# Filler matmuls on the tensor engine at start-up, before the first scores and at the end of layer 0's attention

A Trainium2 kernel in raw Bass, reviewed for correctness before it was run.

## The reference

~~~python
import numpy as np
import jax
import jax.numpy as jnp
def _softmax(x, axis=-1):
    return jax.nn.softmax(x, axis=axis)
def _gelu(x):
    return jax.nn.gelu(x, approximate=True)
def _silu(x):
    return jax.nn.silu(x)
def _sigmoid(x):
    return jax.nn.sigmoid(x)
def _layernorm(x, axis=-1, eps=1e-05):
    m = jnp.mean(x, axis=axis, keepdims=True)
    v = jnp.var(x, axis=axis, keepdims=True)
    return (x - m) / jnp.sqrt(v + eps)
def _scatter_add(tgt, idx, src, axis=0):
    return tgt.at[idx].add(src)
def _segment_sum(src, seg, n):
    return jax.ops.segment_sum(src, seg, n)
kernel_name = 'mk_flamingo_gated_d2_seqx_r8_8f7188'
def setup_inputs(seed: int=0):
    np.random.seed(seed)
    _w = jnp.asarray
    def _rec_inputs():
        import jax
        import jax.numpy as jnp
        _rk = jax.random.key(seed)
        x = 7.22e-05 + 1 * jax.random.normal(jax.random.fold_in(_rk, 1), (16, 128, 128), jnp.float32)
        _lenS = 128 - jax.random.randint(jax.random.fold_in(_rk, 7), (16,), 0, max(1, 128 // 4) + 1, jnp.int32)
        _lenS2 = 120 - jax.random.randint(jax.random.fold_in(_rk, 8), (16,), 0, max(1, 120 // 4) + 1, jnp.int32)
        _ctx_1024P = jax.random.normal(jax.random.fold_in(_rk, 11), (16, 16, 128), jnp.float32)
        _ctx_1024c = jax.random.dirichlet(jax.random.fold_in(_rk, 511), 0.3 * jnp.ones((16,), jnp.float32), (16, 120))
        _ctx_1024t = jnp.einsum('bsk,bkd->bsd', _ctx_1024c, _ctx_1024P)
        _ctx_1024t = _ctx_1024t * jax.lax.rsqrt(jnp.mean(jnp.square(_ctx_1024t)) + 1e-12) * 0.953939
        ctx_1024 = 4.13588e-05 + 0.999923 * (_ctx_1024t + 0.3 * jax.random.normal(jax.random.fold_in(_rk, 611), (16, 120, 128), jnp.float32))
        _validS = jnp.arange(128)[None, :] < _lenS[:, None]
        _validS2 = jnp.arange(120)[None, :] < _lenS2[:, None]
        _causal = jnp.tril(jnp.ones((128, 128), dtype=bool))
        mask_Bx1xSxS2_bk1 = jnp.broadcast_to(_validS2[:, None, None, :], (16, 1, 128, 120))
        _g = jax.random.normal(jax.random.fold_in(_rk, 9001), (2, 2), jnp.float32)
        _g = jnp.sign(_g) * jnp.maximum(jnp.abs(_g), 1.0) + (_g == 0) * 1.0
        g_xattn = _g[0]
        g_ffn = _g[1]
        return (x, ctx_1024, mask_Bx1xSxS2_bk1, g_xattn, g_ffn)
    x, ctx_1024, mask_Bx1xSxS2_bk1, g_xattn, g_ffn = _rec_inputs()
    def _L0_xattn_setup():
        import jax, jax.numpy as jnp
        import numpy as np
        B, S, D, H = (4, 256, 128, 16)
        HD = D // H
        key = jax.random.key(seed)
        ks = jax.random.split(key, 12)
        scale = 1.0 / np.sqrt(D)
        inp = {'queries': jax.random.normal(ks[0], (B, S, D), jnp.float32), 'keys': jax.random.normal(ks[1], (B, S, D), jnp.float32), 'values': jax.random.normal(ks[2], (B, S, D), jnp.float32), 'mask': jax.random.randint(ks[3], (B, 1, S, S), 0, 2).astype(bool), 'Wq': jax.random.normal(ks[4], (D, D), jnp.float32) * scale, 'bq': jnp.zeros((D,), jnp.float32), 'Wk': jax.random.normal(ks[5], (D, D), jnp.float32) * scale, 'bk': jnp.zeros((D,), jnp.float32), 'Wv': jax.random.normal(ks[6], (D, D), jnp.float32) * scale, 'bv': jnp.zeros((D,), jnp.float32), 'Wo': jax.random.normal(ks[7], (D, D), jnp.float32) * scale, 'bo': jnp.zeros((D,), jnp.float32)}
        return inp
    _L0_xattn_all = _L0_xattn_setup()
    _L0_xattn_in = {k: v for k, v in _L0_xattn_all.items() if k in ('Wq', 'bq', 'Wk', 'bk', 'Wv', 'bv', 'Wo', 'bo')}
    del _L0_xattn_all
    def _L0_ffn_setup():
        import jax, jax.numpy as jnp
        import numpy as np
        B, S, D, E, H, K = (4, 256, 128, 8, 64, 2)
        key = jax.random.key(seed)
        ks = jax.random.split(key, 11)
        sc = 0.02
        return {'x': jax.random.normal(ks[0], (B, S, D), dtype=jnp.float32), 'gate_W': jax.random.normal(ks[1], (D, E), dtype=jnp.float32) * sc, 'W1': jax.random.normal(ks[2], (E, D, H), dtype=jnp.float32) * sc, 'b1': jnp.zeros((E, H), dtype=jnp.float32), 'W2': jax.random.normal(ks[3], (E, H, D), dtype=jnp.float32) * sc, 'b2': jnp.zeros((E, D), dtype=jnp.float32), 'Ws1': jax.random.normal(ks[4], (D, H), dtype=jnp.float32) * sc, 'bs1': jnp.zeros((H,), dtype=jnp.float32), 'Ws2': jax.random.normal(ks[5], (H, D), dtype=jnp.float32) * sc, 'bs2': jnp.zeros((D,), dtype=jnp.float32), 'route_scale': jnp.ones((), dtype=jnp.float32)}
    _L0_ffn_all = _L0_ffn_setup()
    _L0_ffn_in = {k: v for k, v in _L0_ffn_all.items() if k in ('gate_W', 'W1', 'b1', 'W2', 'b2', 'Ws1', 'bs1', 'Ws2', 'bs2', 'route_scale')}
    del _L0_ffn_all
    def _L1_xattn_setup():
        import jax, jax.numpy as jnp
        import numpy as np
        MODEL_DIM = 128
        HEADS = 16
        HEAD_DIM = MODEL_DIM // HEADS
        OUT_DIM = 128
        B, S = (2, 256)
        def _split_heads(x):
            b, s, _ = x.shape
            return x.reshape(b, s, HEADS, HEAD_DIM).transpose(0, 2, 1, 3)
        key = jax.random.key(seed)
        ks = jax.random.split(key, 10)
        scale = 1.0 / np.sqrt(MODEL_DIM)
        return {'query': jax.random.normal(ks[0], (B, S, MODEL_DIM), dtype=jnp.float32), 'bank': jax.random.normal(ks[1], (B, S, MODEL_DIM), dtype=jnp.float32), 'Wq': jax.random.normal(ks[2], (MODEL_DIM, MODEL_DIM), dtype=jnp.float32) * scale, 'bq': jnp.zeros((MODEL_DIM,), dtype=jnp.float32), 'Wk': jax.random.normal(ks[3], (MODEL_DIM, MODEL_DIM), dtype=jnp.float32) * scale, 'bk': jnp.zeros((MODEL_DIM,), dtype=jnp.float32), 'Wv': jax.random.normal(ks[4], (MODEL_DIM, MODEL_DIM), dtype=jnp.float32) * scale, 'bv': jnp.zeros((MODEL_DIM,), dtype=jnp.float32), 'Wo': jax.random.normal(ks[5], (OUT_DIM, MODEL_DIM), dtype=jnp.float32) * scale, 'bo': jnp.zeros((OUT_DIM,), dtype=jnp.float32)}
    _L1_xattn_all = _L1_xattn_setup()
    _L1_xattn_in = {k: v for k, v in _L1_xattn_all.items() if k in ('Wq', 'bq', 'Wk', 'bk', 'Wv', 'bv', 'Wo', 'bo')}
    del _L1_xattn_all
    def _L1_ffn_setup():
        import jax, jax.numpy as jnp
        import numpy as np
        DIM = 128
        def _reference_tuple_inner(x, W_r, W_k, W_v, mu_r, mu_k):
            B, T, C = x.shape
            x_prev = jnp.concatenate([jnp.zeros((B, 1, C), x.dtype), x[:, :-1, :]], axis=1)
            xr = mu_r * x + (1.0 - mu_r) * x_prev
            xk = mu_k * x + (1.0 - mu_k) * x_prev
            r = jax.nn.sigmoid(jnp.einsum('btc,dc->btd', xr, W_r))
            k = jnp.einsum('btc,dc->btd', xk, W_k)
            k_act = jnp.square(jax.nn.relu(k))
            out = r * jnp.einsum('btc,dc->btd', k_act, W_v)
            new_state = x[:, -1, :]
            return (out, new_state)
        key = jax.random.key(seed)
        ks = jax.random.split(key, 6)
        B, T, C = (8, 256, DIM)
        x = jax.random.normal(ks[0], (B, T, C), dtype=jnp.float32)
        s = 1.0 / np.sqrt(C)
        W_r = jax.random.uniform(ks[1], (C, C), jnp.float32, -s, s)
        W_k = jax.random.uniform(ks[2], (C, C), jnp.float32, -s, s)
        W_v = jax.random.uniform(ks[3], (C, C), jnp.float32, -s, s)
        mu_r = jax.random.uniform(ks[4], (C,), jnp.float32)
        mu_k = jax.random.uniform(ks[5], (C,), jnp.float32)
        return {'x': x, 'W_r': W_r, 'W_k': W_k, 'W_v': W_v, 'mu_r': mu_r, 'mu_k': mu_k}
    _L1_ffn_all = _L1_ffn_setup()
    _L1_ffn_in = {k: v for k, v in _L1_ffn_all.items() if k in ('W_r', 'W_k', 'W_v', 'mu_r', 'mu_k')}
    del _L1_ffn_all
    return {'x': x, 'ctx_1024': ctx_1024, 'mask_Bx1xSxS2_bk1': mask_Bx1xSxS2_bk1, 'g_xattn': g_xattn, 'g_ffn': g_ffn, 'L0_xattn_Wq': _L0_xattn_in['Wq'], 'L0_xattn_bq': _L0_xattn_in['bq'], 'L0_xattn_Wk': _L0_xattn_in['Wk'], 'L0_xattn_bk': _L0_xattn_in['bk'], 'L0_xattn_Wv': _L0_xattn_in['Wv'], 'L0_xattn_bv': _L0_xattn_in['bv'], 'L0_xattn_Wo': _L0_xattn_in['Wo'], 'L0_xattn_bo': _L0_xattn_in['bo'], 'L0_ffn_gate_W': _L0_ffn_in['gate_W'], 'L0_ffn_W1': _L0_ffn_in['W1'], 'L0_ffn_b1': _L0_ffn_in['b1'], 'L0_ffn_W2': _L0_ffn_in['W2'], 'L0_ffn_b2': _L0_ffn_in['b2'], 'L0_ffn_Ws1': _L0_ffn_in['Ws1'], 'L0_ffn_bs1': _L0_ffn_in['bs1'], 'L0_ffn_Ws2': _L0_ffn_in['Ws2'], 'L0_ffn_bs2': _L0_ffn_in['bs2'], 'L0_ffn_route_scale': _L0_ffn_in['route_scale'], 'L1_xattn_Wq': _L1_xattn_in['Wq'], 'L1_xattn_bq': _L1_xattn_in['bq'], 'L1_xattn_Wk': _L1_xattn_in['Wk'], 'L1_xattn_bk': _L1_xattn_in['bk'], 'L1_xattn_Wv': _L1_xattn_in['Wv'], 'L1_xattn_bv': _L1_xattn_in['bv'], 'L1_xattn_Wo': _L1_xattn_in['Wo'], 'L1_xattn_bo': _L1_xattn_in['bo'], 'L1_ffn_W_r': _L1_ffn_in['W_r'], 'L1_ffn_W_k': _L1_ffn_in['W_k'], 'L1_ffn_W_v': _L1_ffn_in['W_v'], 'L1_ffn_mu_r': _L1_ffn_in['mu_r'], 'L1_ffn_mu_k': _L1_ffn_in['mu_k']}
def reference(x, ctx_1024, mask_Bx1xSxS2_bk1, g_xattn, g_ffn, L0_xattn_Wq, L0_xattn_bq, L0_xattn_Wk, L0_xattn_bk, L0_xattn_Wv, L0_xattn_bv, L0_xattn_Wo, L0_xattn_bo, L0_ffn_gate_W, L0_ffn_W1, L0_ffn_b1, L0_ffn_W2, L0_ffn_b2, L0_ffn_Ws1, L0_ffn_bs1, L0_ffn_Ws2, L0_ffn_bs2, L0_ffn_route_scale, L1_xattn_Wq, L1_xattn_bq, L1_xattn_Wk, L1_xattn_bk, L1_xattn_Wv, L1_xattn_bv, L1_xattn_Wo, L1_xattn_bo, L1_ffn_W_r, L1_ffn_W_k, L1_ffn_W_v, L1_ffn_mu_r, L1_ffn_mu_k):
    import jax
    import jax.numpy as jnp
    def _L0_xattn_ref(queries, keys, values, mask, Wq, bq, Wk, bk, Wv, bv, Wo, bo):
        import jax, jax.numpy as jnp
        import numpy as np
        B, S, D, H = (4, 256, 128, 16)
        HD = D // H
        b, sq, d = queries.shape
        def split_heads(x):
            return x.reshape(b, x.shape[1], H, HD).transpose(0, 2, 1, 3)
        q = split_heads(queries @ Wq + bq)
        k = split_heads(keys @ Wk + bk)
        v = split_heads(values @ Wv + bv)
        scores = jnp.einsum('bhqd,bhkd->bhqk', q, k) / jnp.sqrt(jnp.float32(HD))
        scores = jnp.where(mask, jnp.float32(-1000000000000000.0), scores)
        attn = jax.nn.softmax(scores, axis=-1)
        ctx = jnp.einsum('bhqk,bhkd->bhqd', attn, v)
        ctx = ctx.transpose(0, 2, 1, 3).reshape(b, sq, d)
        return ctx @ Wo + bo
    def _L0_ffn_ref(x, gate_W, W1, b1, W2, b2, Ws1, bs1, Ws2, bs2, route_scale):
        import jax, jax.numpy as jnp
        import numpy as np
        B, S, D, E, H, K = (4, 256, 128, 8, 64, 2)
        scores = jax.nn.sigmoid(x @ gate_W) * route_scale
        topk_scores, topk_idx = jax.lax.top_k(scores, K)
        topk_w = topk_scores / topk_scores.sum(-1, keepdims=True)
        onehot = jax.nn.one_hot(topk_idx, E, dtype=x.dtype)
        gate_full = jnp.einsum('bsk,bske->bse', topk_w, onehot)
        h = jax.nn.gelu(jnp.einsum('bsd,edh->bseh', x, W1) + b1, approximate=False)
        y = jnp.einsum('bseh,ehd->bsed', h, W2) + b2
        expert_out = jnp.einsum('bse,bsed->bsd', gate_full, y)
        shared = jax.nn.gelu(x @ Ws1 + bs1, approximate=False) @ Ws2 + bs2
        return expert_out + shared
    def _L1_xattn_ref(query, bank, Wq, bq, Wk, bk, Wv, bv, Wo, bo):
        import jax, jax.numpy as jnp
        import numpy as np
        MODEL_DIM = 128
        HEADS = 16
        HEAD_DIM = MODEL_DIM // HEADS
        OUT_DIM = 128
        B, S = (2, 256)
        def _split_heads(x):
            b, s, _ = x.shape
            return x.reshape(b, s, HEADS, HEAD_DIM).transpose(0, 2, 1, 3)
        q = _split_heads(query @ Wq.T + bq)
        k = _split_heads(bank @ Wk.T + bk)
        v = _split_heads(bank @ Wv.T + bv)
        score_scale = jnp.sqrt(jnp.float32(HEAD_DIM))
        scores = jnp.einsum('bhqd,bhkd->bhqk', q / score_scale, k)
        attn = jax.nn.softmax(scores, axis=-1)
        ctx = jnp.einsum('bhqk,bhkd->bhqd', attn, v)
        b, h, sq, hd = ctx.shape
        ctx = ctx.transpose(0, 2, 1, 3).reshape(b, sq, MODEL_DIM)
        return ctx @ Wo.T + bo
    def _L1_ffn_ref(x, W_r, W_k, W_v, mu_r, mu_k):
        import jax, jax.numpy as jnp
        import numpy as np
        DIM = 128
        def _reference_tuple_inner(x, W_r, W_k, W_v, mu_r, mu_k):
            B, T, C = x.shape
            x_prev = jnp.concatenate([jnp.zeros((B, 1, C), x.dtype), x[:, :-1, :]], axis=1)
            xr = mu_r * x + (1.0 - mu_r) * x_prev
            xk = mu_k * x + (1.0 - mu_k) * x_prev
            r = jax.nn.sigmoid(jnp.einsum('btc,dc->btd', xr, W_r))
            k = jnp.einsum('btc,dc->btd', xk, W_k)
            k_act = jnp.square(jax.nn.relu(k))
            out = r * jnp.einsum('btc,dc->btd', k_act, W_v)
            new_state = x[:, -1, :]
            return (out, new_state)
        return _reference_tuple_inner(x, W_r, W_k, W_v, mu_r, mu_k)[0]
    x = x + jnp.tanh(g_xattn[0]) * _L0_xattn_ref(_layernorm(x, axis=-1), ctx_1024, ctx_1024, mask_Bx1xSxS2_bk1, L0_xattn_Wq, L0_xattn_bq, L0_xattn_Wk, L0_xattn_bk, L0_xattn_Wv, L0_xattn_bv, L0_xattn_Wo, L0_xattn_bo)
    x = x + jnp.tanh(g_ffn[0]) * _L0_ffn_ref(_layernorm(x, axis=-1), L0_ffn_gate_W, L0_ffn_W1, L0_ffn_b1, L0_ffn_W2, L0_ffn_b2, L0_ffn_Ws1, L0_ffn_bs1, L0_ffn_Ws2, L0_ffn_bs2, L0_ffn_route_scale)
    x = x + jnp.tanh(g_xattn[1]) * _L1_xattn_ref(_layernorm(x, axis=-1), ctx_1024, L1_xattn_Wq, L1_xattn_bq, L1_xattn_Wk, L1_xattn_bk, L1_xattn_Wv, L1_xattn_bv, L1_xattn_Wo, L1_xattn_bo)
    x = x + jnp.tanh(g_ffn[1]) * _L1_ffn_ref(_layernorm(x, axis=-1), L1_ffn_W_r, L1_ffn_W_k, L1_ffn_W_v, L1_ffn_mu_r, L1_ffn_mu_k)
    return x
_drawn_inputs = setup_inputs
def setup_inputs(seed=0):
    import zlib
    import numpy as np
    out = dict(_drawn_inputs(seed))
    spreads = {'g_ffn': (-1.0, 0.6),
     'L0_xattn_bq': (0.0, 0.365),
     'L0_xattn_bk': (0.0, 0.8),
     'L0_xattn_bv': (0.0, 0.1),
     'L0_xattn_bo': (0.0, 0.1),
     'L0_ffn_b1': (0.0, 0.8),
     'L0_ffn_b2': (0.0, 0.1),
     'L0_ffn_bs1': (0.0, 0.8),
     'L0_ffn_bs2': (0.0, 0.1),
     'L1_xattn_bq': (0.0, 0.441),
     'L1_xattn_bk': (0.0, 0.8),
     'L1_xattn_bv': (0.0, 0.1),
     'L1_xattn_bo': (0.0, 0.1)}
    factors = {'L0_ffn_W1': 6.899,
     'L0_ffn_W2': 6.217,
     'L0_ffn_Ws1': 4.812,
     'L0_ffn_Ws2': 4.361,
     'L1_ffn_W_r': 3.769,
     'L1_ffn_mu_r': 8.0}
    for name, (base, spread) in spreads.items():
        noise = np.random.default_rng([zlib.crc32(name.encode()), seed]).standard_normal(out[name].shape)
        drawn = base * np.exp(spread * noise) if base else spread * noise
        out[name] = jnp.asarray(drawn.astype(out[name].dtype))
    for name, factor in factors.items():
        out[name] = (out[name] * factor).astype(out[name].dtype)
    return out
~~~

## The kernel before

This version passed the check below.

Parts that the change does not touch are left out, as marked.

~~~python
import concourse.bass as bass
from concourse import mybir
from contextlib import ExitStack
F32 = mybir.dt.float32
BF16 = mybir.dt.bfloat16
U8 = mybir.dt.uint8
ALU = mybir.AluOpType
ACT = mybir.ActivationFunctionType
AX = mybir.AxisListType
B, S, SK, D = 16, 128, 120, 128
H, HD = 16, 8
E, HID = 8, 64
PARTS = 3
STACK = PARTS * PARTS * HD
ROWS = STACK + PARTS
VW = 32
NG, GB = 4, 4
GT, GK = GB * S, GB * SK
UNITS, UH = 4, 4
LAYERS = 2
MASKED = -float(2 ** 50)
EPS = 1e-5
SCALE = float(HD) ** -0.5
K_STEPS, Q_STEPS, V_STEP, TURN_STEP = (1, 4, 5), (5, 6, 8), 10, 3
LAG = 10
NBLK = E * HID // 128
def gated_blocks(nc, x, ctxT, mask, wts, w2sh, bcols, brows, gates, ident, identh, negidh, sel, rank, onesrows, out):
    ctx = ExitStack()
    with ctx:
        def sb(name, shape, dt=F32):
            return ctx.enter_context(nc.sbuf_tensor(name, shape, dt))
        def sem(name):
            return ctx.enter_context(nc.semaphore(name))
        X = sb("X", [S, B, D])
        CT = sb("CT", [D, B * SK])
        WT = sb("WT", [128, 21 * 128])
        W2S = sb("W2S", [HID + E + 1, 128])
        BC = sb("BC", [128, 13])
        BR = sb("BR", [128, LAYERS, 128])
        GA = sb("GA", [128, 5])
        TG = sb("TG", [128, 4])
        IDF = sb("IDF", [128, 128])
        IDH = sb("IDH", [128, 128], BF16)
        NEG = sb("NEG", [128, 128], BF16)
        SEL = sb("SEL", [128, NBLK * 128], BF16)
        RANK = sb("RANK", [128, B, E])
        MU8 = sb("MU8", [S, B, SK], U8)
        MB = sb("MB", [S, B, SK], BF16)
        tgbo = sb("tgbo", [128, LAYERS, 128])
        epsT = sb("epsT", [128, GB])
        warm = sb("warm", [128, GB])
        powT = sb("powT", [128, GB])
        st6 = sb("st6", [S, GB, 6])
        mv = sb("mv", [S, GB, 2])
        ve = sb("ve", [S, GB])
        rstd = sb("rstd", [S, GB])
        xn = sb("xn", [S, GB, D])
        xnT = sb("xnT", [D, GT])
        qp = sb("qp", [128, PARTS, GT], BF16)
        kp = sb("kp", [128, PARTS, GK], BF16)
        QS = [sb(f"QS{i}", [ROWS, 2, H, GT // 2], BF16) for i in range(2)]
        KS = [sb(f"KS{i}", [ROWS, 2, H, GK // 2], BF16) for i in range(2)]
        VS = [sb(f"VS{i}", [SK, GB, H, VW]) for i in range(3)]
        nmx = [sb(f"nmx{i}", [S, H]) for i in range(2)]
        nmr = sb("nmr", [S, H])
        nmp = [sb(f"nmp{i}", [S, PARTS, H], BF16) for i in range(2)]
        nmT = [sb(f"nmT{i}", [PARTS * H, S], BF16) for i in range(2)]
        P = [sb(f"P{i}", [SK, H, S]) for i in range(2)]
        cx = [sb(f"cx{i}", [128, UNITS * S]) for i in range(2)]
        rec = sb("rec", [S, H])
        cn = [sb(f"cn{i}", [S, D]) for i in range(2)]
        cT = [sb(f"cT{i}", [D, S]) for i in range(2)]
        XT4 = sb("XT4", [D, NG, GT])
        FF = sb("FF", [128, 10, GT])
        hT = FF[:, 0:NBLK, :]
        hs = FF[:, NBLK:2 * NBLK, :]
        h5 = [FF[0:HID + E + 1, 2 * NBLK + i, :] for i in range(2)]
        sc = sb("sc", [S, B, E])
        m1 = sb("m1", [S, B])
        m2 = sb("m2", [S, B])
        eq = sb("eq", [S, B, E])
        mw = sb("mw", [S, B])
        oh1 = sb("oh1", [S, B, E])
        oh2 = sb("oh2", [S, B, E])
        s2 = sb("s2", [S, B, E])
        den = sb("den", [S, B])
        gr = sb("gr", [S, B, E])
        gp = sb("gp", [S, B, PARTS, E], BF16)
        gx = sb("gx", [S, B, HID + E + 1])
        gpT = sb("gpT", [128, GT], BF16)
        xsh = sb("xsh", [D, B, S + 1])
        feature = lambda i: FF[:, i, :].rearrange("p (b s) -> p b s", s=S)
        xd = feature(0)
        xr = [feature(1), feature(2)]
        xk = [feature(3), feature(4)]
        rs = feature(5)
        kre = FF[:, 6, :]
        ksq = FF[:, 7, :]
        yv = [feature(8), feature(9)]
        bank = [ctx.enter_context(nc.psum_tensor(f"bank{i}", [128, 512], F32)) for i in range(8)]
        qparts = nc.dram_tensor("qparts", [2, 2, PARTS, HD, H, GT // 2], BF16).ap()
        kparts = nc.dram_tensor("kparts", [2, 2, PARTS, HD, H, GK // 2], BF16).ap()
        def W(i, n=128):
            return WT[:, i * 128:i * 128 + n]
        WQ, WK, WV, WO = [0, 4], [1, 5], [2, 6], [3, 7]
        W1, WSH, WGATE, W2, WR, WKK, WVV = 8, 12, 13, 14, 18, 19, 20
        x_in = [sem(f"x_in{i}") for i in range(NG)]
        w_in = sem("w_in"); w_in1 = sem("w_in1"); c_in2 = sem("c_in2"); w_in2 = sem("w_in2"); w_in3 = sem("w_in3"); c_in = sem("c_in"); m_in = sem("m_in")
        ones_in = sem("ones_in")
        tg_ok = sem("tg_ok"); mb_ok = sem("mb_ok")
        pool_c = sem("pool_c")
        dve_c = sem("dve_c")
        ln_var = sem("ln_var"); ln_rstd = sem("ln_rstd"); xn_ok = sem("xn_ok"); xb_ok = sem("xb_ok")
        xt_done = sem("xt_done"); xt_evac = sem("xt_evac")
        q_done = sem("q_done"); q_evac = sem("q_evac")
        q_st = sem("q_st"); q_ld = [[sem(f"q_ld{i}{f}") for f in range(2)] for i in range(2)]
        k_done = sem("k_done"); k_evac = sem("k_evac")
        k_st = sem("k_st"); k_ld = [[sem(f"k_ld{i}{f}") for f in range(2)] for i in range(2)]
        v_done = sem("v_done"); v_evac = sem("v_evac"); bo_done = sem("bo_done"); bo_ok = sem("bo_ok")
        qm_done = sem("qm_done"); max_done = sem("max_done"); nm_ok = sem("nm_ok")
        nt_done = sem("nt_done"); nt_evac = sem("nt_evac"); m_ld = [sem("m_ld0"), sem("m_ld1")]
        km_done = sem("km_done"); exp_done = sem("exp_done")
        pv_done = sem("pv_done"); cx_ok = sem("cx_ok"); cb_done = sem("cb_done"); cn_ok = sem("cn_ok"); ct_done = sem("ct_done"); ct_evac = sem("ct_evac")
        op_done = sem("op_done"); xa_ok = sem("xa_ok")
        lg_done = sem("lg_done"); lg_evac = sem("lg_evac"); g_ok = sem("g_ok"); gt_done = sem("gt_done"); gt_evac = sem("gt_evac")
        h_done = sem("h_done"); h_act = sem("h_act"); gb_done = sem("gb_done"); hs_ok = sem("hs_ok")
        y_done = sem("y_done"); xf_ok = sem("xf_ok")
        xd_ok = sem("xd_ok"); xr_ok = sem("xr_ok"); xk_ok = sem("xk_ok")
        r_done = sem("r_done"); r_act = sem("r_act"); kk_done = sem("kk_done"); kr_ok = sem("kr_ok"); ks_ok = sem("ks_ok")
        vv_done = sem("vv_done"); y_ok = sem("y_ok"); xo_ok = sem("xo_ok"); o_out = sem("o_out")
        block = ctx.enter_context(nc.Block())
        def bseq(Bi):
            return Bi % B, Bi // GB, Bi % GB
        NB = LAYERS * B
        KVB = bank[6]
        QB = bank[7]
        FILL = B + 3
        KR = [(0, 1), (2, 3)]
        def prep_at(L, s):
            g, p = divmod(s + 5, GB)
            G = L * NG + g
            return (G, p) if g <= NG and G < LAYERS * NG else (None, None)
        def ffn_norm_at(s):
            g, r = divmod(s - 10, GB)
            return g if s >= 10 and r == 0 and g < NG - 1 else None
        def ffn_turn_at(s):
            return NG - 2 if s == B + 3 else ffn_norm_at(s) if s < B else None
        LN_ORDER = [(0, 0), (0, 1), (0, 2), (0, 3), (1, 0), (1, 1), (1, 2), (1, 3),
                    (2, 0), (2, 1), (2, 2), (2, 3), (3, 0), (3, 1), (3, 2), (3, 3)]
        def ln_no(phase, g):
            return LN_ORDER.index((phase, g))
        @block.sync
        def _(sp):
            def x_load(g):
                sp.dma_start(X[:, GB * g:GB * g + GB, :], x[GB * g:GB * g + GB, :, :].rearrange("b s d -> s b d")).then_inc(x_in[g], 16)
            x_load(0)
# ... lines 157 to 176 left out
            def k_store(G):
                sp.wait_ge(k_evac, PARTS * (G + 1))
                if G >= 2:
                    for f in range(2):
                        sp.wait_ge(k_ld[G % 2][f], 16 * PARTS * (G // 2))
                for p in range(PARTS):
                    sp.dma_start(kparts[G % 2, :, p].rearrange("f d h t -> (d h) f t"), kp[:, p, :].rearrange("r (f t) -> r f t", f=2)).then_inc(k_st, 16)
            def k_load(G, f, Bi=None):
# ... lines 185 to 189 left out
                for a in range(PARTS):
                    if Bi is not None:
                        sp.wait_ge(qm_done, Bi * UNITS + a + 1)
                    sp.dma_start(KS[G % 2][a * n:(a + 1) * n, f, :, :], src).then_inc(k_ld[G % 2][f], 16)
            def q_store(G):
                sp.wait_ge(q_evac, PARTS * (G + 1))
# ... lines 196 to 198 left out
                for p in range(PARTS):
                    sp.dma_start(qparts[G % 2, :, p].rearrange("f d h t -> (d h) f t"), qp[:, p, :].rearrange("r (f t) -> r f t", f=2)).then_inc(q_st, 16)
            def q_load(G, f, Bi=None):
                sp.wait_ge(q_st, 16 * PARTS * (G + 1))
                if G >= 2:
                    sp.wait_ge(km_done, (GB * (G - 2) + 2 * (f + 1)) * UNITS)
# ... lines 205 to 243 left out
        def _(po):
# ... lines 245 to 255 left out
            def bias_on_x(G):
                L, g = G // NG, G % NG
                po.wait_ge(xn_ok, ln_no(2 * L, g) + 1)
                po.wait_ge(bo_ok, L + 1)
                xg = X[:, GB * g:GB * g + GB, :]
                po.tensor_tensor(xg, xg, tgbo[:, L, :].unsqueeze(1).broadcast_to([S, GB, D]), ALU.add).then_inc(xb_ok, 1)
# ... lines 262 to 308 left out
        def _(v):
# ... lines 310 to 347 left out
            def row_max(Bi, r):
                U = Bi * UNITS + r
# ... lines 350 to 352 left out
                ins = nc.vector.tensor_reduce(nmx[Bi % 2][:, UH * r:UH * r + UH],
                                              bank[U % 2][:, 0:UH * SK].rearrange("p (h k) -> p h k", k=SK),
                                              AX.X, ALU.max, negate=True)
                ins.then_inc(max_done, 1)
            def parts_and_normalise(Bi, Bn):
# ... lines 358 to 373 left out
                    pv = bank[4][:, :].rearrange("p (h c) -> p h c", c=VW)
                if a:
                    v.wait_ge(dve_c, first)
                    second = mark(nc.vector.tensor_tensor(nmr[:, :], nmx[i][:, :], nmp[i][:, 0, :], ALU.subtract))
                if c:
                    total = mark(nc.vector.reciprocal(rec[:, :], pv[:, :, HD]))
                if a:
                    v.wait_ge(dve_c, second)
                    third = mark(nc.vector.tensor_copy(nmp[i][:, 1, :], nmr[:, :]))
                if c:
                    v.wait_ge(dve_c, total)
                    nc.vector.tensor_tensor(cn[Bn % 2][:, :].rearrange("p (h d) -> p h d", d=HD), pv[:, :, 0:HD],
                                            rec[:, :].unsqueeze(2).broadcast_to([S, H, HD]), ALU.mult).then_inc(cn_ok, 1)
                if a:
                    v.wait_ge(dve_c, third)
                    nc.vector.tensor_tensor(nmp[i][:, 2, :], nmr[:, :], nmp[i][:, 1, :], ALU.subtract).then_inc(nm_ok, 1)
            def add_attention(Bi):
                b, G, k = bseq(Bi)
                v.wait_ge(op_done, Bi + 1)
                if k == 0:
                    v.wait_ge(xb_ok, G + 1)
                nc.vector.scalar_tensor_tensor(X[:, b, :], bank[5][:, 0:128], TG[:, 2 * (Bi // B):2 * (Bi // B) + 1],
                                               X[:, b, :], ALU.mult, ALU.add).then_inc(xa_ok, 1)
            def bias_row(L):
                v.wait_ge(bo_done, LAYERS)
                v.wait_ge(w_in1, 64)
                v.wait_ge(tg_ok, 1)
                link(nc.vector.tensor_tensor(tgbo[:, L, :], bank[4][:, 128 * L:128 * L + 128], BR[:, L, :], ALU.add))
                nc.vector.tensor_scalar(tgbo[:, L, :], tgbo[:, L, :], TG[:, 2 * L:2 * L + 1], None, ALU.mult).then_inc(bo_ok, 1)
            def last_k(G):
                v.wait_ge(k_done, PARTS * (G + 1))
                L = G // NG
                nc.vector.tensor_scalar(kp[:, PARTS - 1, :], KVB[:, 0:GK], BC[:, 2 * L + 1:2 * L + 2], None, ALU.add).then_inc(k_evac, 1)
            def last_q(G):
                v.wait_ge(q_done, PARTS * (G + 1))
                L = G // NG
                nc.vector.tensor_scalar(qp[:, PARTS - 1, :], QB[:, :], BC[:, 2 * L:2 * L + 1], None, ALU.add).then_inc(q_evac, 1)
            ln(0, 0)
            ln_apply(0, 0)
            v.wait_ge(w_in, 64)
            last_k(0)
            v.wait_ge(m_in, 16)
            nc.vector.tensor_scalar(MB[:, :, :], MU8[:, :, :], MASKED, None, ALU.mult).then_inc(mb_ok, 1)
            last_q(0)
            ln(0, 1)
            ln_apply(0, 1)
            def moe_top(lo, hi):
                v.wait_ge(lg_evac, hi // GB)
                if lo == 0:
                    v.wait_ge(w_in2, 80)
                c = sc[:, lo:hi, :]
                link(nc.vector.tensor_scalar(c, c, 1.0, None, ALU.add))
                link(nc.vector.reciprocal(c, c))
                link(nc.vector.tensor_scalar(c, c, GA[:, 4:5], None, ALU.mult))
                best(sc, m1, oh1, lo, hi)
                link(nc.vector.scalar_tensor_tensor(s2[:, lo:hi, :], oh1[:, lo:hi, :], -1e30, c, ALU.mult, ALU.add))
            def wide(x, lo, hi):
                return x[:, lo:hi].unsqueeze(2).broadcast_to([S, hi - lo, E])
            def best(src, m, oh, lo, hi):
                e = eq[:, lo:hi, :]
                link(nc.vector.tensor_reduce(m[:, lo:hi], src[:, lo:hi, :], AX.X, ALU.max))
                link(nc.vector.tensor_tensor(e, src[:, lo:hi, :], wide(m, lo, hi), ALU.is_equal))
                link(nc.vector.tensor_tensor(e, e, RANK[:, lo:hi, :], ALU.mult))
                link(nc.vector.tensor_reduce(mw[:, lo:hi], e, AX.X, ALU.max))
                link(nc.vector.tensor_tensor(oh[:, lo:hi, :], e, wide(mw, lo, hi), ALU.is_equal))
            def moe_gate(lo, hi):
                if lo == 0:
                    v.wait_ge(pool_c, 8)
                n = slice(lo, hi)
                best(s2, m2, oh2, lo, hi)
                link(nc.vector.tensor_tensor(den[:, n], m1[:, n], m2[:, n], ALU.add))
                link(nc.vector.reciprocal(den[:, n], den[:, n]))
                for m, oh in ((m1, oh1), (m2, oh2)):
                    link(nc.vector.tensor_tensor(m[:, n], m[:, n], den[:, n], ALU.mult))
                    link(nc.vector.tensor_tensor(oh[:, n, :], oh[:, n, :], wide(m, lo, hi), ALU.mult))
# ... lines 449 to 495 left out
            for L in range(LAYERS):
                for s in range(B + 6):
# ... lines 498 to 503 left out
                    for r in range(UNITS):
                        u = UNITS * p + r if G is not None else None
                        if u == K_STEPS[2] + 1:
                            last_k(G)
                        if u == Q_STEPS[2] + 1 and G != NG:
# ... lines 509 to 579 left out
        def _(a):
# ... lines 581 to 591 left out
            def first_q_store():
                a.wait_ge(q_evac, PARTS)
                for p in range(PARTS):
                    a.dma_start(qparts[0, :, p].rearrange("f d h t -> (d h) f t"), qp[:, p, :].rearrange("r (f t) -> r f t", f=2)).then_inc(q_st, 16)
            def first_q_load(f):
                a.wait_ge(q_st, 16 * PARTS)
                n = PARTS * HD
                for p in range(PARTS):
                    a.dma_start(QS[0][p * n:(p + 1) * n, f, :, :],
                                qparts[0, f, p].rearrange("d h t -> d (h t)").unsqueeze(1).broadcast_to([HD, PARTS, H * GT // 2])).then_inc(q_ld[0][f], 16)
            def xt_copy(phase, g):
                n = ln_no(phase, g)
                a.wait_ge(xt_done, n + 1)
                src = (KVB if phase == 3 or phase == 1 and g < NG - 1 else QB)[:, :]
                if phase == 1:
                    nc.scalar.activation(XT4[:, g, :], src, ACT.Copy).then_inc(xt_evac, 1)
# ... lines 608 to 611 left out
            def q_part(G, p):
                a.wait_ge(q_done, PARTS * G + p + 1)
                if G >= 1 and p == 0:
                    a.wait_ge(q_st, 16 * PARTS * G)
                L = G // NG
                nc.scalar.activation(qp[:, p, :], QB[:, :], ACT.Identity, bias=BC[:, 2 * L:2 * L + 1]).then_inc(q_evac, 1)
            def k_part(G, p):
                a.wait_ge(k_done, PARTS * G + p + 1)
                if G >= 1 and p == 0:
                    a.wait_ge(k_st, 16 * PARTS * G)
                L = G // NG
                nc.scalar.activation(kp[:, p, :], KVB[:, 0:GK], ACT.Identity, bias=BC[:, 2 * L + 1:2 * L + 2]).then_inc(k_evac, 1)
            def v_copy(G):
                a.wait_ge(v_done, G + 1)
                if G >= 3:
                    a.wait_ge(pv_done, GB * (G - 2))
                nc.scalar.activation(VS[G % 3][:, :, :, 0:HD],
                                     KVB[0:SK, :].rearrange("p (b h d) -> p b h d", h=H, d=HD), ACT.Copy).then_inc(v_evac, 1)
            def nt_copy(Bi):
                a.wait_ge(nt_done, Bi + 1)
# ... lines 632 to 634 left out
            def exps(Bi, r):
                U = Bi * UNITS + r
# ... lines 637 to 652 left out
            def prep(G, u):
                for p in range(PARTS - 1):
                    if u == K_STEPS[p] + 1:
                        k_part(G, p)
                    if u == Q_STEPS[p] + 1 and G != NG:
# ... lines 658 to 673 left out
            def logit_exp(g):
                a.wait_ge(lg_done, g + 1)
                nc.scalar.activation(sc[:, GB * g:GB * g + GB, :], (KVB if g < NG - 1 else QB)[:, 0:GB * E].rearrange("p (b e) -> p b e", e=E),
                                     ACT.Exp, scale=-1.0).then_inc(lg_evac, 1)
            def gt_copy(g):
# ... lines 679 to 700 left out
            def r_sig(g):
                a.wait_ge(r_done, g + 1)
                if g >= 1:
                    a.wait_ge(y_ok, g)
                nc.scalar.activation(rs, QB[:, :].rearrange("p (b d) -> p b d", d=D), ACT.Sigmoid).then_inc(r_act, 1)
            for L in range(LAYERS):
                for u in range(UNITS):
                    prep(L * NG + 1, u)
                for s in range(B + 6):
                    G, p = prep_at(L, s)
                    for r in range(UNITS):
# ... lines 712 to 721 left out
                        U = UNITS * s + r - LAG
# ... lines 723 to 735 left out
                        k_relu(s - FILL + 1)
                    if L == 1 and s in (FILL - 1, FILL + 1):
                        r_sig((s - FILL + 1) // 2)
                if L == 0:
                    gt_copy(0)
                    for k in range(2, NBLK + 1):
                        gelu(0, k)
                    for g in range(NG):
                        if g == NG - 1:
                            nc.scalar.activation(warm[:, :], epsT[:, :], ACT.Exp)
                        if g + 1 < NG:
                            for k in range(NBLK + 1):
                                gelu(g + 1, k)
                                if g == 0 and k == 2:
                                    xt_copy(1, NG - 1)
                                if g == 2 and k == 1:
                                    xt_copy(2, 0)
                                if g == 2 and k in (2, 3):
                                    q_part(NG, k - 2)
                        if g == 0:
                            logit_exp(NG - 1)
                        if g + 1 < NG:
                            gt_copy(g + 1)
                else:
                    k_relu(NG - 2)
                    xt_copy(3, NG - 1)
                    r_sig(NG - 2)
                    k_relu(NG - 1)
                    r_sig(NG - 1)
        @block.tensor
        def _(pe):
            mm = nc.tensor.matmul
            kv_reader = [None]
            q_reader = [None]
            def bank_read(reader):
                if reader[0]:
                    pe.wait_ge(*reader[0])
            def k_proj(G, p):
                L, g = G // NG, G % NG
                if p == 0:
                    bank_read(kv_reader)
                    mm(KVB[:, 0:GK], W(WK[L]), CT[:, g * GK:(g + 1) * GK], start=True, stop=True).then_inc(k_done, 1)
                    kv_reader[0] = (k_evac, PARTS * (G + 1))
                else:
                    pe.wait_ge(k_evac, PARTS * G + p)
                    mm(KVB[:, 0:GK], NEG[:, :], kp[:, p - 1, :], start=False, stop=True, skip_group_check=True).then_inc(k_done, 1)
            def turn(phase, g):
                n = ln_no(phase, g)
                o, reader = (KVB, kv_reader) if phase == 3 or phase == 1 and g < NG - 1 else (QB, q_reader)
                bank_read(reader)
                pe.wait_ge(xn_ok, n + 1)
                for i in range(GB):
                    last = nc.tensor.transpose(o[:, i * S:(i + 1) * S], xn[:, i, :], IDF[:, :])
                last.then_inc(xt_done, 1)
                reader[0] = (xt_evac, n + 1)
            def q_proj(G, p):
                L, g = G // NG, G % NG
                if p == 0:
                    bank_read(q_reader)
                    mm(QB[:, :], W(WQ[L]), xnT[:, :], start=True, stop=True).then_inc(q_done, 1)
                    q_reader[0] = (q_evac, PARTS * (G + 1))
                else:
                    pe.wait_ge(q_evac, PARTS * G + p)
                    mm(QB[:, :], NEG[:, :], qp[:, p - 1, :], start=False, stop=True, skip_group_check=True).then_inc(q_done, 1)
            def v_proj(G):
                L, g = G // NG, G % NG
                bank_read(kv_reader)
                for i in range(GB):
                    c = (g * GB + i) * SK
                    last = mm(KVB[0:SK, i * D:(i + 1) * D], CT[:, c:c + SK], W(WV[L]), start=True, stop=True)
                last.then_inc(v_done, 1)
                kv_reader[0] = (v_evac, G + 1)
            def bias_product(L):
                mm(bank[4][:, 128 * L:128 * L + 128], BC[:, 11 + L:12 + L].broadcast_to([128, 128]), W(WO[L]), start=True, stop=True).then_inc(bo_done, 1)
            def scores_q(Bi, r):
                b, G, k = bseq(Bi)
                U = Bi * UNITS + r
# ... lines 813 to 815 left out
                if r == 0 and k % 2 == 0:
                    pe.wait_ge(q_ld[G % 2][k // 2], 16 * PARTS * (G // 2 + 1))
                    pe.wait_ge(k_ld[G % 2][k // 2], 16 * PARTS * (G // 2 + 1))
                masked = Bi < B
                if masked:
                    mm(o[:, 0:UH * SK].rearrange("p (h k) -> p h k", k=SK), IDH[:, :],
                       MB[:, b, :].unsqueeze(1).broadcast_to([S, UH, SK]), start=True, stop=False, skip_group_check=True)
                for j in range(UH):
                    h = UH * r + j
                    last = mm(o[:, j * SK:(j + 1) * SK], QS[G % 2][0:STACK, k // 2, h, (k % 2) * S:(k % 2 + 1) * S],
                              KS[G % 2][0:STACK, k // 2, h, (k % 2) * SK:(k % 2 + 1) * SK], start=not masked, stop=True, skip_group_check=True)
                last.then_inc(qm_done, 1)
            def scores_k(Bi, r):
                b, G, k = bseq(Bi)
                U = Bi * UNITS + r
# ... lines 831 to 836 left out
                if masked:
                    mm(o[0:SK, :].rearrange("p (h s) -> p h s", s=S), MB[:, b, :],
                       IDH[:, :].unsqueeze(1).broadcast_to([S, UH, S]), start=True, stop=False, skip_group_check=True)
                for j in range(UH):
                    h = UH * r + j
                    last = mm(o[0:SK, j * S:(j + 1) * S], KS[G % 2][0:ROWS, k // 2, h, (k % 2) * SK:(k % 2 + 1) * SK],
                              QS[G % 2][0:ROWS, k // 2, h, (k % 2) * S:(k % 2 + 1) * S], start=not masked, stop=True, skip_group_check=True)
                last.then_inc(km_done, 1)
            def turn_max(Bi):
# ... lines 846 to 854 left out
            def values(Bi):
# ... lines 856 to 859 left out
                else:
                    pe.wait_ge(bo_ok, LAYERS)
                if k == 0:
                    pe.wait_ge(v_evac, G + 1)
                for r in range(UNITS):
                    for j in range(UH):
                        h = UH * r + j
                        last = mm(bank[4][VW * j:VW * (j + 1), r * S:(r + 1) * S], VS[G % 3][:, k, h, :], P[Bi % 2][:, h, :],
                                  start=True, stop=True, skip_group_check=True)
                last.then_inc(pv_done, 1)
            def turn_back(Bi):
# ... lines 871 to 880 left out
            def out_proj(Bi):
                pe.wait_ge(ct_evac, Bi + 1)
                mm(bank[5][:, 0:128], cT[Bi % 2][:, :], W(WO[Bi // B]), start=True, stop=True).then_inc(op_done, 1)
            def prep(G, u):
                if u in K_STEPS:
                    k_proj(G, K_STEPS.index(u))
                if u == TURN_STEP and G != NG:
                    turn(2 * (G // NG), G % NG)
# ... lines 889 to 892 left out
            def hidden(g, k):
# ... lines 894 to 896 left out
                if k < NBLK:
                    mm(bank[j % 2][:, :], W(W1 + k), XT4[:, g, :], start=True, stop=True).then_inc(h_done, 1)
                else:
                    mm(bank[j % 2][:, :], W(WSH), XT4[:, g, :], start=True, stop=True).then_inc(h_done, 1)
            def turn_gates(g):
                pe.wait_ge(g_ok, g // 2 + 1)
                if g >= 1:
                    pe.wait_ge(gt_evac, g)
                else:
                    pe.wait_ge(xa_ok, B)
                    bank_read(kv_reader)
                for i in range(GB):
                    nc.tensor.transpose(bank[5][:, :].bitcast(BF16)[0:PARTS * E, 512 + i * S:512 + (i + 1) * S],
# ... lines 910 to 913 left out
            def logits(g):
                o, reader = (KVB, kv_reader) if g < NG - 1 else (QB, q_reader)
                bank_read(reader)
                for i in range(GB):
                    last = mm(o[:, i * E:(i + 1) * E], XT4[:, g, i * S:(i + 1) * S], W(WGATE, E), start=True, stop=True)
                last.then_inc(lg_done, 1)
                reader[0] = (lg_evac, g + 1)
            def gate_rows(g, k):
# ... lines 922 to 924 left out
                if i >= 2:
                    pe.wait_ge(hs_ok, i - 1)
                mm(bank[2 + i % 2][:, :], SEL[:, k * 128:(k + 1) * 128], gpT[:, :], start=True, stop=True).then_inc(gb_done, 1)
            def moe_out(g, i):
                if i == 0:
                    pe.wait_ge(hs_ok, (g + 1) * NBLK)
                    pe.wait_ge(h_act, (g + 1) * (NBLK + 1))
                    if g == 0:
                        pe.wait_ge(cn_ok, B)
                    else:
                        pe.wait_ge(xf_ok, g)
                for k in range(NBLK + 1):
                    lhs = hs[:, k, i * S:(i + 1) * S] if k < NBLK else h5[g % 2][:, i * S:(i + 1) * S]
                    rhs = W(W2 + k) if k < NBLK else W2S[:, :]
                    last = mm(bank[4][:, i * D:(i + 1) * D], lhs, rhs, start=(k == 0), stop=(k == NBLK))
                if i == GB - 1:
                    last.then_inc(y_done, 1)
            def kr_mix(g):
                pe.wait_ge(xk_ok, g + 1)
                if g == 0:
                    pe.wait_ge(max_done, NB * UNITS)
                if g == 1:
                    pe.wait_ge(exp_done, NB * UNITS)
                if g >= 2:
                    pe.wait_ge(ks_ok, g - 1)
                mm(bank[KR[g % 2][0]][:, :], W(WKK), xk[g % 2].rearrange("p b s -> p (b s)"), start=True, stop=True).then_inc(kk_done, 1)
                pe.wait_ge(xr_ok, g + 1)
                if g >= 1:
                    pe.wait_ge(r_act, g)
                for i in range(GB):
                    last = mm(QB[:, i * D:(i + 1) * D], xr[g % 2][:, i, :], W(WR), start=True, stop=True)
                last.then_inc(r_done, 1)
                q_reader[0] = (r_act, g + 1)
            def v_mix(g):
                pe.wait_ge(ks_ok, g + 1)
                if g >= 2:
                    pe.wait_ge(y_ok, g - 1)
                for i in range(GB):
                    last = mm(bank[KR[g % 2][1]][:, i * D:(i + 1) * D], ksq[:, i * S:(i + 1) * S], W(WVV), start=True, stop=True)
                last.then_inc(vv_done, 1)
            pe.wait_ge(w_in, 64)
            pe.wait_ge(c_in, 16)
            k_proj(0, 0)
            turn(0, 0)
            k_proj(0, 1)
            q_proj(0, 0)
            k_proj(0, 2)
            q_proj(0, 1)
            q_proj(0, 2)
            pe.wait_ge(w_in1, 64)
            v_proj(0)
            pe.wait_ge(c_in2, 16)
            pe.wait_ge(pool_c, 10)
            pe.wait_ge(mb_ok, 1)
            pe.wait_ge(ones_in, 32)
            for L in range(LAYERS):
                for u in range(UNITS):
                    prep(L * NG + 1, u)
                for s in range(B + 6):
                    G, p = prep_at(L, s)
                    for r in range(UNITS):
                        if s < B:
                            scores_q(L * B + s, r)
                        if r == (2 if s > 1 else 0) and 1 <= s < B + 1:
                            turn_max(L * B + s - 1)
                        U = UNITS * s + r - LAG
                        if 0 <= U < B * UNITS:
                            scores_k(L * B + U // UNITS, U % UNITS)
                        if r == 1 and 6 <= s < B + 3:
                            out_proj(L * B + s - 6)
                        if r == 0 and 4 <= s < B + 4:
                            values(L * B + s - 4)
                        if r == 2 and 4 <= s < B + 4:
                            turn_back(L * B + s - 4)
                        if r == 3 and 5 <= s < B + 4 or r == 0 and s == B + 4:
                            turn_ctx(L * B + s - 5 if r == 3 else L * B + B - 1)
                        if r == 1 and s == B + 4:
                            out_proj(L * B + B - 1)
                        if G is not None:
                            prep(G, UNITS * p + r)
                        if r == 3 and ffn_turn_at(s) is not None:
                            turn(2 * L + 1, ffn_turn_at(s))
                        if L == 0 and r == 0 and ffn_turn_at(s - 1) is not None:
                            logits(ffn_turn_at(s - 1))
                        if L == 1 and s == 0:
                            moe_out(NG - 1, r)
                    if L == 0 and s == 1:
                        pe.wait_ge(w_in3, 16)
                        bias_product(0)
                        bias_product(1)
                    if L == 0 and s == 8:
                        pe.wait_ge(w_in2, 80)
                    if L == 0 and s == B + 1:
                        pe.wait_ge(max_done, B * UNITS)
                        hidden(0, 0)
                        hidden(0, 1)
                    if L == 1 and s == FILL - 1:
                        kr_mix(0)
                    if L == 1 and s == FILL:
                        kr_mix(1)
                    if s in (B + 2, B + 3):
                        out_proj(L * B + s - 5)
                    if L == 1 and s == FILL:
                        v_mix(0)
                if L == 0:
                    pe.wait_ge(exp_done, B * UNITS)
                    turn_gates(0)
                    for k in range(2, NBLK + 1):
                        hidden(0, k)
                    for g in range(NG - 1):
                        for k in range(NBLK + 1):
                            if k < NBLK and (g, k) != (2, 0):
                                gate_rows(g, k)
                            hidden(g + 1, k)
                            if (g, k) == (2, 0):
                                gate_rows(g, k)
                            if g == 0 and k == 2:
                                turn(1, NG - 1)
                            if g == 2 and k == 1:
                                turn(2, 0)
                            if g == 2 and k >= 2:
                                q_proj(NG, k - 2)
# ... lines 1047 to 1066 left out
def kernel(**inputs):
# ... lines 1068 to 1115 left out
    for name, v in arrays.items():
        v = np.ascontiguousarray(v)
        named[f"in_{name}"] = v
        args.append(nc.dram_tensor(f"in_{name}", v.shape, mb.dt.from_np(v.dtype), kind="ExternalInput").ap())
    out = nc.dram_tensor("out_0", (B, S, D), mb.dt.float32, kind="ExternalOutput").ap()
# ... lines 1121 to 1124 left out
~~~

## The change

The tensor engine's clock drops when it sits idle, so the change gives it throwaway work where the kernel waits on loads, on the first query and key round trips through DRAM, and on the tail of layer 0's attention. A constant bf16 tile `idle` is set once by the vector engine. `keep_warm(n)` then multiplies it by itself into the query bank `QB` at moments when that bank holds nothing still needed. The results are never read, and every later user of `QB` starts a fresh product there.

~~~diff
--- before.py
+++ after.py
@@ -49,8 +49,9 @@
         tgbo = sb("tgbo", [128, LAYERS, 128])
         epsT = sb("epsT", [128, GB])
         warm = sb("warm", [128, GB])
         powT = sb("powT", [128, GB])
+        idle = sb("idle", [128, 512], BF16)
         st6 = sb("st6", [S, GB, 6])
         mv = sb("mv", [S, GB, 2])
         ve = sb("ve", [S, GB])
         rstd = sb("rstd", [S, GB])
@@ -115,9 +116,9 @@
         q_done = sem("q_done"); q_evac = sem("q_evac")
         q_st = sem("q_st"); q_ld = [[sem(f"q_ld{i}{f}") for f in range(2)] for i in range(2)]
         k_done = sem("k_done"); k_evac = sem("k_evac")
         k_st = sem("k_st"); k_ld = [[sem(f"k_ld{i}{f}") for f in range(2)] for i in range(2)]
-        v_done = sem("v_done"); v_evac = sem("v_evac"); bo_done = sem("bo_done"); bo_ok = sem("bo_ok")
+        v_done = sem("v_done"); v_evac = sem("v_evac"); bo_done = sem("bo_done"); bo_ok = sem("bo_ok"); idle_ok = sem("idle_ok")
         qm_done = sem("qm_done"); max_done = sem("max_done"); nm_ok = sem("nm_ok")
         nt_done = sem("nt_done"); nt_evac = sem("nt_evac"); m_ld = [sem("m_ld0"), sem("m_ld1")]
         km_done = sem("km_done"); exp_done = sem("exp_done")
         pv_done = sem("pv_done"); cx_ok = sem("cx_ok"); cb_done = sem("cb_done"); cn_ok = sem("cn_ok"); ct_done = sem("ct_done"); ct_evac = sem("ct_evac")
@@ -407,8 +408,9 @@
             def last_q(G):
                 v.wait_ge(q_done, PARTS * (G + 1))
                 L = G // NG
                 nc.vector.tensor_scalar(qp[:, PARTS - 1, :], QB[:, :], BC[:, 2 * L:2 * L + 1], None, ALU.add).then_inc(q_evac, 1)
+            nc.vector.memset(idle[:, :], 1.0).then_inc(idle_ok, 1)
             ln(0, 0)
             ln_apply(0, 0)
             v.wait_ge(w_in, 64)
             last_k(0)
@@ -769,8 +771,13 @@
             q_reader = [None]
             def bank_read(reader):
                 if reader[0]:
                     pe.wait_ge(*reader[0])
+            def keep_warm(n):
+                pe.wait_ge(idle_ok, 1)
+                bank_read(q_reader)
+                for i in range(n):
+                    mm(QB[:, :], idle[:, 0:128], idle[:, :], start=True, stop=True)
             def k_proj(G, p):
                 L, g = G // NG, G % NG
                 if p == 0:
                     bank_read(kv_reader)
@@ -961,8 +968,9 @@
                     pe.wait_ge(y_ok, g - 1)
                 for i in range(GB):
                     last = mm(bank[KR[g % 2][1]][:, i * D:(i + 1) * D], ksq[:, i * S:(i + 1) * S], W(WVV), start=True, stop=True)
                 last.then_inc(vv_done, 1)
+            keep_warm(12)
             pe.wait_ge(w_in, 64)
             pe.wait_ge(c_in, 16)
             k_proj(0, 0)
             turn(0, 0)
@@ -979,8 +987,14 @@
             pe.wait_ge(ones_in, 32)
             for L in range(LAYERS):
                 for u in range(UNITS):
                     prep(L * NG + 1, u)
+                    if L == 0 and u == K_STEPS[0]:
+                        pe.wait_ge(q_st, 16 * PARTS)
+                        keep_warm(12)
+                if L == 0:
+                    pe.wait_ge(k_ld[0][0], 16 * PARTS)
+                    keep_warm(14)
                 for s in range(B + 6):
                     G, p = prep_at(L, s)
                     for r in range(UNITS):
                         if s < B:
@@ -1005,8 +1019,10 @@
                         if r == 3 and ffn_turn_at(s) is not None:
                             turn(2 * L + 1, ffn_turn_at(s))
                         if L == 0 and r == 0 and ffn_turn_at(s - 1) is not None:
                             logits(ffn_turn_at(s - 1))
+                        if L == 0 and B + 2 <= s <= B + 4:
+                            keep_warm(2)
                         if L == 1 and s == 0:
                             moe_out(NG - 1, r)
                     if L == 0 and s == 1:
                         pe.wait_ge(w_in3, 16)
~~~

## The check

The check is the build for the chip, then a run in the instruction-level simulator with its race detector on. The run must end, and the outputs must be finite and agree with the reference within bounds. The ways it can end:

A. it passes
B. a data race: two accesses to the same memory (SBUF, PSUM or DRAM) that nothing orders, a PSUM bank conflict among them
C. a semaphore race: a wait that different increments can meet, or an increment or clear that is not ordered with a wait and can change what the wait sees
D. deadlock or hang: instructions wait on each other for ever, whether the build finds the cycle, the simulator stops, or the run times out
E. NaN or inf turns up in an output or on the way
F. wrong values: finite, but they differ from the reference by more than the check allows
G. a read of memory that was never written or still holds another tile's data, or an access out of bounds
H. the build refuses the kernel: no space, an operand or instruction that the hardware rules do not allow, or a check of the builder such as low-precision accumulation
I. the chip stops the program with an error

## The review, before the run

**QB (bank 7), the only shared memory newly written.** Each burst runs `bank_read(q_reader)` first, so the question is whether `q_reader` names the last reader and whether a burst can land inside the three-step sum of `q_proj`.

- Start-up: `q_reader` is None and nothing has used QB. `turn(0, 0)` and `q_proj(0, 0)` follow on the same engine and overwrite.
- After `u == K_STEPS[0]` (u = 1): the last writer was `q_proj(0, 2)`, and `q_reader` is `(q_evac, 3)`. That count covers two ACT parts and `last_q(0)`, so the sum is finished and read.
- After the four `prep(1, u)` calls: `turn(0, 1)` ran at u = 3, so `q_reader` is `(xt_evac, 2)`. `q_proj(1, 0)` comes at u = 5, which is s = 0, r = 1, so no sum is open. The transposed data is already in `xnT` when the burst writes.
- s = 18, 19, 20 of layer 0: `prep_at` returns None from s = 15. Group 4 skips its turn, and its query part belongs to the later FFN section. The last QB use is `q_proj(3, 2)` at s = 9, so the wait is `q_evac >= 12`. The turn at s = 19 and its logits are phase 1 with g = 2, which use KVB. `turn(1, 3)` takes QB only in the FFN section.

Later users open with `start=True` or a transpose, as they did over earlier QB contents, so the bits left set do no harm. The filler groups open and close in each instruction and leave no group pending.

**Deadlock.** Three new PE waits matter.

- `q_st >= 48`: needs ACT's `first_q_store`, hence `q_evac >= 3`, hence `last_q(0)`. All of `q_proj(0, *)` is earlier in PE order, and PE has already waited for `mb_ok`, which DVE raises just before `last_q(0)`. `k_proj(1, 0)`, wanted by ACT's `k_part(1, 0)`, is issued before the wait.
- `k_ld[0][0] >= 48`: `scores_q(0, 0)`, the next real PE work, makes the same wait, so it adds nothing.
- `xt_evac >= 2` before any scores: needs ACT's `xt_copy(0, 1)`, whose call is in a part left out. If it follows the `+ 1` pattern of the other steps it runs at u = 4, before `k_part(1, 1)` at u = 5, which needs the `k_proj(1, 1)` that PE issues after the burst. Placed behind that part, it would form a cycle. This place deserves the least trust. The naming, and the need for `xnT` at u = 5, both point to u = 4.

**Semaphore counts.** `idle_ok` gets one increment and is waited at 1. The next `q_st` increments come from group 1's store. That needs `q_evac >= 6`, hence `q_proj(1, 0)`, which PE issues after its wait. Only the three first-store DMAs can make 48. `k_ld[0][0]` next rises for group 2, far later. `q_evac` passes 12 only after `q_proj(4, 0)`, also later on PE.

**The idle tile.** It is written once, by `memset(...).then_inc(idle_ok, 1)`. Every burst waits on that, and nothing rewrites it, so there is no race and no unwritten read.

**Space.** The listed SBUF tensors sum to about 206,120 bytes per partition. The new tile adds 1,024, giving about 207,144. The Trainium skill's SBUF page leaves about 208 KiB, or 212,992 bytes, after the descriptor scratch. Some 5.8 kB remains for padding. One more semaphore stays under the 256 on the core, of which some are reserved.

**Shapes and rules.** The product is bf16 128×128 by 128×512 into fp32 512 columns, exactly one 2 KiB bank, the limit stated on the skill's PSUM page. The two operands overlap only as reads.

**Numerics.** Each filler value is 128, finite and never consumed. The real arithmetic and its order do not change.

Chances: A 0.91, B 0.015, C 0.01, D 0.035, E 0.003, F 0.007, G 0.003, H 0.015, I 0.002.

Forecast: A

## The result

The version passed the check. It also gave the right result on a Trainium2 chip.

## An earlier try

An earlier version of this change failed with a semaphore race:

~~~text
SemaphoreRace: PE (I-2965) waits for semaphore $125 q_ld00 >= 16, which can be met by Activation (I-2103) (incremented it to 16) and also by Activation (I-2105) (incremented it to 48): on hardware the wait may pass after either.
~~~

From that version to this one:

~~~diff
--- before.py
+++ after.py
@@ -986,22 +986,20 @@
             pe.wait_ge(mb_ok, 1)
             pe.wait_ge(ones_in, 32)
             for L in range(LAYERS):
                 for u in range(UNITS):
                     prep(L * NG + 1, u)
                     if L == 0 and u == K_STEPS[0]:
                         pe.wait_ge(q_st, 16 * PARTS)
                         keep_warm(12)
                 if L == 0:
-                    for p in range(1, PARTS):
-                        pe.wait_ge(q_ld[0][0], 16 * p)
-                        bank_read(q_reader)
-                        keep_warm(10)
+                    pe.wait_ge(k_ld[0][0], 16 * PARTS)
+                    keep_warm(14)
                 for s in range(B + 6):
                     G, p = prep_at(L, s)
                     for r in range(UNITS):
                         if s < B:
                             scores_q(L * B + s, r)
                         if r == (2 if s > 1 else 0) and 1 <= s < B + 1:
                             turn_max(L * B + s - 1)
                         U = UNITS * s + r - LAG
                         if 0 <= U < B * UNITS:
~~~

## Which parts matter

Each of these was run through the same check:

- the change without its part at lines 411 to 411 (from `ln(0, 0)`) of the kernel before: deadlocked ("DeadlockException: Deadlock detected! / simulate(): machine quiescent with 39 timeline(s) still parked — deadlock: /   core 0 I-2084: parked on SemWait { wait: SyncWait { sync_type: semaphore, id: 129, ant_name: Some("k_done"), wait_mode: sem_ge_imm, wait_value: Some(1), wait_reg: None }, receive_overhead_ns: 8 }")

## Why

The change adds idle work on one engine. It can go wrong at three kinds of place: the waits it adds, the bank it overwrites and the tile it reads.

**Waits on counts that several DMAs raise.** This is where the earlier try failed. It waited `q_ld[0][0]` for `16 * p` with p = 1 and then 2. `first_q_load` on the scalar engine starts three DMAs per half, each raising that semaphore by 16, so 16 can be reached by whichever lands first. The tool named the wait for 16 and two DMAs that could meet it.

The version that passes waits only on full totals. `pe.wait_ge(q_st, 16 * PARTS)` is 48, and the three DMAs of `first_q_store` make exactly 48. The next rise of `q_st` belongs to group 1. It needs `q_evac` at 6, hence `q_proj(1, 0)`, which the tensor engine issues only after this wait.

`pe.wait_ge(k_ld[0][0], 16 * PARTS)` is also 48, the total of group 0's three loads of half 0. `scores_q(0, 0)` makes the same wait a little later, so it brings no new dependency. Waiting `q_ld[0][0]` for 48 ahead of the third burst would follow the same rule; not run there.

**The query bank.** Every burst calls `bank_read(q_reader)` before it writes `QB`.
- At start-up nothing has used the bank.
- After u = 1 the reader is `(q_evac, 3)`, so both scalar-engine copies and `last_q(0)` are done.
- After u = 3, `turn(0, 1)` has set it to `(xt_evac, 2)`, and `q_proj(1, 0)` comes only at u = 5.
- At s = 18 to 20, `q_proj(3, 2)` lies back at s = 9, so the wait is `(q_evac, 12)`. The turn at s = 19 and the logits at s = 20 have phase 1 and g = 2, and both use `KVB`.

No burst falls between the three steps of a `q_proj`, where steps 1 and 2 add with `start=False`. A burst after u = 5, 6 or 7 would hang: `q_proj(1, 0)` sets `q_reader` to `(q_evac, 6)`, so `bank_read` would wait for a count that needs `q_proj(1, 2)`, issued later on the same engine. Without `bank_read`, such a burst would overwrite a partial sum, and the third burst could overwrite transposed data still being copied out. None of these was run.

**The bits the fillers leave set.** Each filler is a whole group with `start=True, stop=True`. The next users are a transpose or the `start=True` step of `q_proj`, so nothing is added to the filler's 128.

**The idle tile.** `nc.vector.memset(idle[:, :], 1.0).then_inc(idle_ok, 1)` is its only writer, and `keep_warm` waits for it. The run without that line deadlocked. In code order, `keep_warm(12)` stands before `k_proj(0, 0)` on the tensor engine. With no increment that engine stays at `idle_ok >= 1`, and `k_done` never rises. The printed waiter, on `k_done` for 1, fits the scalar engine's `k_part(0, 0)`. The tensor engine's own wait is not in the printed text.

**Deadlock through `xt_evac`.** The third burst needs `xt_copy(0, 1)` to run without waiting for later tensor-engine work. Its call is not in the printed lines, but the run ended, which closes the question.

**Not settled.** No run removed a `bank_read` or moved a burst, so the part about `QB` rests on the code and on a race detector that reported nothing.

## On a chip

Right values on a Trainium2 chip are reported for this version, so what stays open is whether the fillers make it faster; no time is shown. The Trainium skill's "TensorE: Matmul & The Clock Gate" page puts the activity window at about 3.4 µs, free-running, and a cold 512-column matmul at about 427 ns. Twelve fillers therefore last about 5.1 µs, longer than one window but not always enough to cover a whole one from start to end.

## The review in hindsight

The forecast was right. Two steps decided it. One is the count "Only the three first-store DMAs can make 48", together with the ordering of the next increments behind the engine's own wait. That is the property the earlier try lacked, with its wait for 16 out of three DMAs. The other is the walk over `q_reader` at each burst, which showed no open sum in `QB`.

The place named as deserving least trust, `xt_evac >= 2` before any scores, was a fair choice, because the call it depends on is not printed; the run closed it.

One small gap: the review says every burst waits on the memset, but its deadlock section does not ask whether the vector engine reaches that memset without waiting for the tensor engine. The printed order points to the answer, since the memset stands ahead of `ln(0, 0)` and of `last_k(0)`, which waits on `k_done`; parts of the vector engine's block before it are not printed, but the run ended. The run without the memset shows that the whole kernel hangs on it.

## What to carry to other kernels

When several DMAs that nothing orders among themselves raise one semaphore, wait only for the full total of all of them, and check that no later DMA's increment can fill that count in place of theirs: the earlier try's wait for 16 out of 48 on `q_ld[0][0]` was refused as a semaphore race, and the same place with a wait for a full 48 on `k_ld[0][0]` passed. When throwaway work is put at the head of an engine's stream, find the one increment that releases it and check that its engine reaches it without needing the blocked one; leaving out that increment hung this kernel. The skill's PSUM page says that a matmul which opens a group clears the written bits of the whole bank in the 32-partition quadrants it writes, so filler in a shared bank must stay out of any sum still open there.
